# A change to a kernel

A Trainium2 kernel in raw Bass. Each change is traced through the code before it is run; then its result is given, and at the end why.

## The inputs

From the reference program:

~~~python
kernel_name = 'mk_early_fusion_embed_d1_tok_img768_r4_b027a6'
~~~

The reference program's inputs, by name, type and shape:

~~~text
x: float32 [32, 3, 84, 84]
x_txt: int32 [32, 128]
L0_tok_conv_w: float32 [192, 3, 16, 16]
L0_tok_conv_b: float32 [192]
L0_tok_pos_table: float32 [1024, 192]
L0_txt_weight: float32 [50257, 192]
L0_attn_Wq: float32 [192, 192]
L0_attn_bq: float32 [192]
L0_attn_Wk: float32 [192, 192]
L0_attn_bk: float32 [192]
L0_attn_Wv: float32 [192, 192]
L0_attn_bv: float32 [192]
L0_attn_alphas: float32 [12, 6]
L0_ffn_shared_gate: float32 [192, 384]
L0_ffn_shared_up: float32 [192, 384]
L0_ffn_shared_down: float32 [384, 192]
L0_ffn_routed_gate: float32 [3, 192, 384]
L0_ffn_routed_up: float32 [3, 192, 384]
L0_ffn_routed_down: float32 [3, 384, 192]
L0_ffn_router_w: float32 [192, 3]
L0_ffn_routing_bias: float32 [3]
~~~

## The kernel

This version passes the check below. Parts that the changes do not touch are left out, as marked.

~~~python
from contextlib import ExitStack
import concourse.bass as bass
from concourse import mybir
ALU = mybir.AluOpType
ACT = mybir.ActivationFunctionType
F32 = mybir.dt.float32
F32R = mybir.dt.float32r
BF16 = mybir.dt.bfloat16
I32 = mybir.dt.int32
AX = mybir.AxisListType.X
P = 128
B = 32
NB = 4
G = B // NB
TXT = 128
IMG = 25
S = TXT + IMG
PAD = 160
COLS = NB * PAD
T = NB + 1
D = 192
HEADS = 12
HD = D // HEADS
QUADS = HEADS // 4
KCONV = 6
QKC = 2 * D // P
E = 4
CH = 3
EC = E * CH
HALF = COLS // 2
NORD = 6
LEVELS = 1024.0
QMIN, QMAX = -127.0, 126.0
ROUND = 12582912.0
EPS = 1e-5
C_QK, C_V, C_R, C_GU = 0, 2 * D, 3 * D, 3 * D + 4
WCOLS = 3664
WPIECE = WCOLS // 8
PROD_Q = [0, 1, 0, 1, 2, 0]
PROD_K = [0, 1, 1, 0, 0, 2]
BIAS0 = 6 * HD
MAX0 = 126
BIAS_Q2 = [0, 1, 0]
class Count:
    def __init__(self, handle, per):
        self.handle, self.per = handle, per
    def wait(self, eng, g, k=None):
        eng.wait_ge(self.handle, g * self.per + (self.per if k is None else k))
def build(nc, a):
    ctx = ExitStack()
    with ctx:
        def sb(name, shape, dt=F32):
            return ctx.enter_context(nc.sbuf_tensor(name, shape, dt))
        def sem(name):
            return ctx.enter_context(nc.semaphore(name))
        def count(name, per):
            return Count(sem(name), per)
        ps = ctx.enter_context(nc.psum_tensor("ps", [P, 8, 512], F32))
        w_hi = sb("w_hi", [P, 2, WCOLS], F32R)
        w_lo = sb("w_lo", [P, 2, WCOLS], F32R)
        w_down = sb("w_down", [P, EC, D])
        w_conv = sb("w_conv", [P, KCONV, D])
        ident = sb("ident", [P, P])
        pos_bias = sb("pos_bias", [P, D])
        v_bias = sb("v_bias", [P, D])
        qk_bias = sb("qk_bias", [P, QKC])
        r_bias = sb("r_bias", [P, T, 3])
        token_ids = sb("token_ids", [P, NB], I32)
        patches = sb("patches", [P, KCONV, P])
        tok = sb("tok", [P, T, D])
        h1 = sb("h1", [P, T, D])
        h2 = sb("h2", [P, T, D])
        xn = [sb(f"xn{i}", [P, T, 2 * P]) for i in (1, 2)]
        ctx_n = sb("ctx_n", [P, D])
        v_all = ctx_n[:]
        stats = sb("stats", [P, 2, T, 6])
        mv = sb("mv", [P, 2, T, 2])
        var_eps = sb("var_eps", [P, 2, T])
        rstd = sb("rstd", [P, 2, T])
        minus_half = sb("minus_half", [P, T])
        eps = sb("eps", [P, T])
        x1t = sb("x1t", [P, 3, COLS], F32R)
        x2t = sb("x2t", [P, 3, COLS], F32R)
        qk_parts = sb("qk_parts", [P, QKC, 3, COLS], BF16)
        q_stack = sb("q_stack", [P, HEADS, COLS], BF16)
        k_stack = sb("k_stack", [P, HEADS, COLS], BF16)
        v_txt = sb("v_txt", [P, NB, HEADS, 32])
        v_img = sb("v_img", [P, NB, QUADS, 32])
        pick = sb("pick", [P, NB, 32])
        mx = sb("mx", [P, P])
        NM = NB * HEADS + NB * QUADS
        neg_max = sb("neg_max", [NM, 2, P], BF16)
        hid = sb("hid", [P, EC, COLS])
        flat = hid[:].rearrange("p e c -> p (e c)")
        prob_t = [flat[:, i * 4 * S:(i + 1) * 4 * S].rearrange("p (h c) -> p h c", h=4) for i in range(2)]
        prob_i = [flat[:, (8 + i) * S:(9 + i) * S] for i in range(2)]
        pos_in = flat[:, 3700:3700 + D]
        CT0 = EC // 2 * COLS - NB * QUADS * P
        ctxt = flat[:, CT0:CT0 + NB * QUADS * P].rearrange("p (b t c) -> p b t c", b=NB, t=QUADS)
        w_stage = [flat[:, i * 2 * WPIECE:(i + 1) * 2 * WPIECE].rearrange("p (k c) -> p k c", k=2) for i in range(4)]
        qk_rest_txt = sb("qk_rest_txt", [P, NB, TXT])
        qk_rest_img = sb("qk_rest_img", [P, NB, IMG])
        ctxi = sb("ctxi", [P, QUADS, P])
        rsum = sb("rsum", [P, HEADS])
        th = sb("th", [P, 2, HALF])
        hg = sb("hg", [P, 2, HALF])
        rt = sb("rt", [P, 8, T, 3])
        logits = sb("logits", [4, T * P])
        alpha_t = flat[0:NORD, 4580:4580 + HEADS]
        cheb = flat[0:NORD, 4600:4600 + NORD * S]
        q_tab = flat[0:HEADS, 5600:5600 + 3 * NORD * PAD // 2].bitcast(BF16).rearrange("h (n c) -> h n c", c=PAD)
        q_tab_rest = h2[0:HEADS].rearrange("h t d -> h (t d)")[:, 0:NORD * S]
        w_loaded = [sem(f"w_loaded{i}") for i in range(4)]
        w_high, w_split = sem("w_high"), sem("w_split")
        small_loaded, late_loaded, down_loaded, consts_ready, tab_ready, tab_stored = (sem(n) for n in ("small_loaded", "late_loaded", "down_loaded", "consts_ready", "tab_ready", "tab_stored"))
        tab_loaded, tab_mm, tab_part, tables_in, k_tail_in, pos_ready = sem("tab_loaded"), sem("tab_mm"), sem("tab_part"), sem("tables_in"), sem("k_tail_in"), sem("pos_ready")
        ids_in, patches_in, emb_in = count("ids_in", 16), count("patches_in", 16), count("emb_in", 16 * NB)
        conv_done = count("conv_done", 1)
        quant, img_tokens = count("quant", 1), count("img_tokens", 1)
        q_a, q_b, clear_done, eps_ready, passed = count("q_a", 1), count("q_b", 1), sem("clear_done"), sem("eps_ready"), sem("passed")
        ln_stat, ln_mv, ln_eps, rstd_ready = ([count(f"{n}{k}", T) for k in (1, 2)] for n in ("ln_stat", "ln_mv", "ln_eps", "rstd_ready"))
        tok_kept, v_biased = count("tok_kept", 1), count("v_biased", 1)
        xn1_normed = count("xn1_normed", T)
        xn1_done, x1t_done, x1_high, x1_split = count("xn1_done", T), count("x1t_done", T), count("x1_high", T), count("x1_split", T)
        xn2_done, x2t_done, x2_high, x2_split = count("xn2_done", T), count("x2t_done", T), count("x2_high", T), count("x2_split", T)
        qk_done, qk_high, qk_sub, qk_mid, qk_low = (count(n, 2 * QKC) for n in ("qk_done", "qk_high", "qk_sub", "qk_mid", "qk_low"))
        nm_stored = count("nm_stored", 16 * 3)
        parts_stored, stacks_in = count("parts_stored", 16 * 4), count("stacks_in", 16 * 9)
        v_mm, v_all_done, v_txt_done, v_img_mm, v_img_done = count("v_mm", NB + 1), count("v_all_done", 1), count("v_txt_done", NB), count("v_img_mm", 1), count("v_img_done", 1)
        s1_done, max_done = count("s1_done", NB * QUADS), count("max_done", NB * QUADS)
        mt_done, nm_high, nm_done = count("mt_done", 1), count("nm_high", 1), count("nm_done", 1)
        nm_in = [count(f"nm_in{b}", 16) for b in range(NB)]
        s2_done, exp_done, pv_done, pv_copied = (count(n, NB * QUADS) for n in ("s2_done", "exp_done", "pv_done", "pv_copied"))
        ct_done, ct_recip, ct_norm, added = count("ct_done", T), count("ct_recip", T), count("ct_norm", T), count("added", T)
        r_copied, r_turned = count("r_copied", 1), count("r_turned", 1)
        r_mm, r_z, r_exp, r_step, gates_ready = count("r_mm", 1), count("r_z", 1), count("r_exp", 1), count("r_step", 8), count("gates_ready", 1)
        gu_done, tanh_done, hg_done, hid_done = count("gu_done", 4 * EC), count("tanh_done", 2 * EC), count("hg_done", 2 * EC), count("hid_done", 2 * EC)
        down_done, comb_done, out_stored = count("down_done", E * T), count("comb_done", E * T), count("out_stored", 16 * (1 + NB))
        parts_d = nc.dram_tensor("parts_scratch", (2, 3, D, COLS), BF16).ap()
        nm_d = nc.dram_tensor("neg_max_scratch", (2, NB, HEADS, S), BF16).ap()
        qtab_d = nc.dram_tensor("qtab_scratch", (3, NORD, HEADS, NB, PAD), BF16).ap()
        QK_BANK = [7, 6]
        GU_BANKS = [(0, 1), (3, 4), (2, 5)]
        V_BANK = [6, 4, 6, 3]
        CTX_BANK = [6, 6, 6, 6, 7]
        X2_BANK = [7, 7, 7, 7, 6]
        X1_BANK = [6, 7, 6, 7, 6]
        def between(j):
            return {0: [("ctx", 4)], 1: [("norm1", 2)], 2: [("x1", 0), ("norm1", 3)], 3: [("x1", 1), ("norm1", 4)], 4: [("x1", 2), ("norm2", 3)],
                    5: [("x1", 3), ("norm2", 4)], 6: [("x1", 4)], 7: [("x2", 3)], 8: [("x2", 4)],
                    9: [("qk", 0), ("qk", 1)], 10: [("qk", 2), ("qk", 3)], 11: [("qk", 4), ("qk", 5)],
                    13: [("router", 0)], 15: [("logits", 0), ("gates", 0)], 16: [("gates", 1)], 17: [("gates", 2)],
                    18: [("gates", 3)], 19: [("gates", 4)], 20: [("gates", 5)]}.get(j, [])
        NORMED_EARLY = 2
        def among(s):
            return {0: [("quant", 1)], 1: [("quant", 2)], 2: [("stat", 0), ("stat", 1)], 3: [("stat", 2), ("stat", 3)],
                    4: [("ctx", 0), ("stat", 4)], 5: [("mv", t) for t in range(T)],
                    6: [("norm2", 0)], 7: [("x2", 0), ("ctx", 1)], 8: [("norm1", 0)],
                    9: [("norm2", 1), ("norm1", 1)], 10: [("x2", 1), ("ctx", 2)],
                    12: [("norm2", 2), ("unit", E * T - 2), ("x2", 2), ("unit", E * T - 1), ("ctx", 3)]}.get(s, [])
        FIRST = 2 * T
        WITH_VALUES = FIRST + 4
        SLOT = [1, 2, 5, 9]
        def unit(u, tail=False):
            v = u % FIRST
            if u < FIRST:
                bank = 6 + v % 2
            elif tail:
                bank = 2 + v % 2
            else:
                bank = 2 if u < WITH_VALUES - 1 else 7 if u < WITH_VALUES + len(SLOT) else 5 if u == E * T - 2 else 2
            return v // 2, v % 2 + 2 * (u // FIRST), bank
        def unit_after(s):
            return [WITH_VALUES + i for i in range(len(SLOT)) if SLOT[i] == s]
        PV_BANK = [5, 2]
        out_g = a["out"].rearrange("(g b) s d -> g b s d", b=NB)
        def qk_source(i):
            if i % 2 == 0:
                return ps[:, QK_BANK[i % 2], 0:NB * TXT].rearrange("p (b c) -> p b c", b=NB)
            return ps[:, QK_BANK[i % 2], 0:NB * 32].rearrange("p (b c) -> p b c", b=NB)[:, :, 0:IMG]
        def qk_part(i, k):
            c = slice(0, TXT) if i % 2 == 0 else slice(TXT, S)
            return qk_parts[:, i // 2, k].rearrange("p (b c) -> p b c", b=NB)[:, :, c]
        def qk_rest_of(i):
            return qk_rest_txt[:] if i % 2 == 0 else qk_rest_img[:]
        def pass_waits(eng):
            eng.sem_inc(passed, 1)
        block = ctx.enter_context(nc.Block())
        @block.sync
        def _(sp):
            def load_tokens(n):
                if not (isinstance(n, int) and n == 0):
                    emb_in.wait(sp, n - 1)
                    pass_waits(sp)
                    conv_done.wait(sp, n - 1)
                    pass_waits(sp)
                sp.dma_start(token_ids[:], a["ids"][n]).then_inc(ids_in.handle, 16)
                sp.dma_start(patches[:], a["patches"][n]).then_inc(patches_in.handle, 16)
            SHARES = [(0, 0, P, 0, 0), (1, 0, D - P, 0, P), (1, D - P, P, 1, 0), (2, 0, P, 1, 2 * P - D)]
            def load_product(stack, qk, i, parts):
                sp.dma_start(stack[HD * i:HD * (i + len(parts))].rearrange("r h c -> r (h c)"),
                             parts_d[qk, parts[0]:parts[-1] + 1].rearrange("s (d h) c -> (s d) (h c)", d=HD)
                             ).then_inc(stacks_in.handle, 16)
# ... lines 204 to 236 left out
            def store_out(n):
                comb_done.wait(sp, n, FIRST + 2 * NB)
                pass_waits(sp)
                sp.dma_start(out_g[n, :, IMG:S, :].rearrange("b s d -> s b d"), h2[:, 0:NB, :]
                             ).then_inc(out_stored.handle, 16)
                comb_done.wait(sp, n)
                pass_waits(sp)
                for b in range(NB):
                    sp.dma_start(out_g[n, b, 0:IMG, :], h2[32 * b:32 * b + IMG, NB, :]
                                 ).then_inc(out_stored.handle, 16)
# ... lines 247 to 276 left out
            def group(g, first=False, left=2):
                load_neg_max(g)
                if left > 1:
                    load_tokens(g + 2)
                if not first:
                    store_out(g - 1)
                if left:
                    exchange(g + 1)
# ... lines 285 to 293 left out
        def _(pool):
# ... lines 295 to 297 left out
            def gather(n):
                ids_in.wait(pool, n)
                if not (isinstance(n, int) and n == 0):
                    tok_kept.wait(pool, n - 1)
                    pass_waits(pool)
                    xn1_done.wait(pool, n - 1)
                pass_waits(pool)
                for b in range(NB):
                    nc.gpsimd.indirect_dma_start(
                        out=tok[:, b, :], out_offset=None, in_=a["table"],
                        in_offset=bass.IndirectOffsetOnAxis(ap=token_ids[:, b:b + 1], axis=0),
                    ).then_inc(emb_in.handle, 16)
            def add_v_bias(n):
                tok_kept.wait(pool, n)
                nc.gpsimd.tensor_tensor(h1[:], h1[:], v_bias[:].unsqueeze(1).broadcast_to([P, T, D]), ALU.add
                                        ).then_inc(v_biased.handle, 1)
            def inv_std(n, k, t0, t1):
                ln_mv[k].wait(pool, n, t1)
                nc.gpsimd.tensor_tensor(var_eps[:, k, t0:t1], mv[:, k, t0:t1, 1], eps[:, t0:t1], ALU.add
                                        ).then_inc(ln_eps[k].handle, t1 - t0)
                ln_eps[k].wait(pool, n, t1)
                nc.gpsimd.tensor_tensor(rstd[:, k, t0:t1], var_eps[:, k, t0:t1], minus_half[:, t0:t1], ALU.pow
                                        ).then_inc(rstd_ready[k].handle, t1 - t0)
            def low_parts(n):
                for i in range(2 * QKC):
                    qk_mid.wait(pool, n, i + 1)
                    nc.gpsimd.tensor_tensor(qk_part(i, 2), qk_rest_of(i), qk_part(i, 1), ALU.subtract
                                            ).then_inc(qk_low.handle, 1)
# ... lines 326 to 329 left out
            def group(g, left=1):
                if left:
                    gather(g + 1)
                add_v_bias(g)
                inv_std(g, 1, 0, 1)
                if left:
                    inv_std(g + 1, 0, 0, T)
                inv_std(g, 1, 1, 2)
                inv_std(g, 1, 2, 3)
                inv_std(g, 1, 3, T)
                if left:
                    low_parts(g + 1)
# ... lines 342 to 346 left out
        def _(act):
            def high_x(n, t, done, high, xt, bank):
                done.wait(act, n, t + 1)
                nc.scalar.activation(xt[:, 0:2, P * t:P * (t + 1)],
                                     ps[:, bank, 0:2 * P].rearrange("p (k c) -> p k c", k=2), ACT.Copy
                                     ).then_inc(high.handle, 1)
            def twice(n, t):
                xn1_normed.wait(act, n, t + 1)
                nc.scalar.activation(xn[0][:, t, D:2 * P], xn[0][:, t, P:D], ACT.Copy).then_inc(xn1_done.handle, 1)
            def keep_tokens(n):
                if not (isinstance(n, int) and n == 0):
                    comb_done.wait(act, n - 1, FIRST - 1)
                quant.wait(act, n)
                img_tokens.wait(act, n)
                nc.scalar.activation(h1[:], tok[:], ACT.Copy).then_inc(tok_kept.handle, 1)
            def high_qk(n, i):
                if i == 0:
                    parts_stored.wait(act, n, 0)
                qk_done.wait(act, n, i + 1)
                nc.scalar.activation(qk_part(i, 0), qk_source(i), ACT.Identity, bias=qk_bias[:, i // 2:i // 2 + 1]
                                     ).then_inc(qk_high.handle, 1)
            def exps(g, s):
                bank = 3 * (s % 2)
                s2_done.wait(act, g, s + 1)
                if s >= 2:
                    pv_done.wait(act, g, s - 1)
                nc.scalar.activation(prob_t[s % 2].rearrange("p (k h) c -> p k (h c)", k=2),
                                     ps[:, bank:bank + 2, 0:2 * S], ACT.Exp, scale=0.25)
                nc.scalar.activation(prob_i[s % 2], ps[:, bank, 2 * S:3 * S], ACT.Exp, scale=0.25
                                     ).then_inc(exp_done.handle, 1)
            def copy_logits(g):
                r_mm.wait(act, g)
                nc.scalar.activation(logits[:, 0:NB * TXT], ps[0:4, 6, 0:NB * TXT], ACT.Copy)
                nc.scalar.activation(logits[:, NB * TXT:T * P], ps[0:4, 7, 0:P], ACT.Copy).then_inc(r_copied.handle, 1)
            def router_exp(g):
                r_z.wait(act, g)
                nc.scalar.activation(rt[:, 1], rt[:, 0], ACT.Exp, scale=-1.0).then_inc(r_exp.handle, 1)
            def tanh(g, j):
                gu_done.wait(act, g, 2 * j + 1)
                if j >= 2:
                    hg_done.wait(act, g, j - 1)
                nc.scalar.activation(th[:, j % 2], ps[:, GU_BANKS[j % 3][0], 0:HALF], ACT.Tanh, scale=0.5
                                     ).then_inc(tanh_done.handle, 1)
            def neg_high(g):
                mt_done.wait(act, g)
                nc.scalar.activation(neg_max[:, 0], ps[0:NM, 5, 0:P], ACT.Copy, scale=-1.0
                                     ).then_inc(nm_high.handle, 1)
            def high_weights(i):
                act.wait_ge(w_loaded[i % 4], 16 * (i // 4 + 1))
                nc.scalar.activation(w_hi[:, :, WPIECE * i:WPIECE * (i + 1)], w_stage[i % 4], ACT.Copy
                                     ).then_inc(w_high, 1)
            for i in range(4):
                high_weights(i)
            for t in range(T):
                twice(0, t)
            for t in range(T):
                high_x(0, t, x1t_done, x1_high, x1t, X1_BANK[t])
            act.wait_ge(small_loaded, 16 * 5)
            act.wait_ge(consts_ready, 1)
            for i in range(2 * QKC):
                high_qk(0, i)
            for i in range(4, 8):
                high_weights(i)
            def values(g, batches):
                for b in batches:
                    v_mm.wait(act, g, b + 2)
                    nc.scalar.activation(v_txt[:, b, :, 0:HD], ps[:, V_BANK[b], 0:D].rearrange("p (h d) -> p h d", d=HD), ACT.Copy
                                         ).then_inc(v_txt_done.handle, 1)
            def img_values(g):
                added.wait(act, g, 0)
                v_mm.wait(act, g, 1)
                nc.scalar.activation(v_all, ps[:, 7, 0:D], ACT.Copy).then_inc(v_all_done.handle, 1)
            def group(g, first=False, left=1):
                keep_tokens(g)
                img_values(g)
                values(g, [0, 1])
                neg_high(g)
                values(g, [2, 3])
                if first:
                    act.wait_ge(w_split, 8)
                for s in range(NB * QUADS + 1):
                    if s < NB * QUADS:
                        exps(g, s)
                    for what, t in among(s):
                        if what == "x2":
                            high_x(g, t, x2t_done, x2_high, x2t, X2_BANK[t])
                if left:
                    for t in range(NORMED_EARLY):
                        twice(g + 1, t)
                for j in range(2 * EC):
                    tanh(g, j)
                    for what, i in between(j - 1):
                        if what == "norm1" and left:
                            twice(g + 1, i)
                    for what, i in between(j):
                        if what == "x2":
                            high_x(g, i, x2t_done, x2_high, x2t, X2_BANK[i])
                        if what == "router":
                            copy_logits(g)
                        if what == "logits":
                            router_exp(g)
                        if what == "x1" and left:
                            high_x(g + 1, i, x1t_done, x1_high, x1t, X1_BANK[i])
                        if what == "qk" and left:
                            high_qk(g + 1, i)
            group(0, first=True)
            with act.Fori(1, G - 1) as g:
                group(g)
            group(G - 1, left=0)
        @block.vector
        def _(dve):
            v = nc.vector
            def quantise(n, step):
                e = tok[:, 0:NB]
                if step == 0:
                    emb_in.wait(dve, n)
                    v.tensor_scalar(e, e, LEVELS, QMIN, ALU.mult, ALU.max).then_inc(q_a.handle, 1)
                if step == 1:
                    q_a.wait(dve, n)
                    v.tensor_scalar(e, e, QMAX, ROUND, ALU.min, ALU.add).then_inc(q_b.handle, 1)
                if step == 2:
                    q_b.wait(dve, n)
                    v.tensor_scalar(e, e, ROUND, 1.0 / LEVELS, ALU.subtract, ALU.mult).then_inc(quant.handle, 1)
                if step == 3:
                    conv_done.wait(dve, n)
                    if not (isinstance(n, int) and n == 0):
                        tok_kept.wait(dve, n - 1)
                    v.tensor_tensor(tok[:, NB], ps[:, 4, 0:D], pos_bias[:], ALU.add).then_inc(img_tokens.handle, 1)
            def stat(n, k, t, src):
                v.bn_stats(stats[:, k, t], src[:, t]).then_inc(ln_stat[k].handle, 1)
            def mean_var(n, k, t):
                ln_stat[k].wait(dve, n, t + 1)
                pass_waits(dve)
                v.bn_aggr(mv[:, k, t], stats[:, k, t]).then_inc(ln_mv[k].handle, 1)
            def norm(n, k, t, src, done):
                rstd_ready[k].wait(dve, n, t + 1)
                if not (isinstance(n, int) and n == 0):
                    (x2t_done if k else x1t_done).wait(dve, n - 1, t + 1)
                m, r = mv[:, k, t, 0:1], rstd[:, k, t:t + 1]
                ins = v.tensor_scalar(xn[k][:, t, 0:D], src[:, t], m, r, ALU.subtract, ALU.mult)
                if k:
                    ins = v.tensor_scalar(xn[k][:, t, D:2 * P], src[:, t, P:D], m, r, ALU.subtract, ALU.mult)
                ins.then_inc(done.handle, 1)
            def split_x(n, t, high, split, xt, bank):
                high.wait(dve, n, t + 1)
                src, c = ps[:, bank, 0:2 * P], slice(P * t, P * (t + 1))
                v.tensor_tensor(xt[:, 2, c], src[:, 0:P], xt[:, 0, c].bitcast(F32), ALU.subtract)
                v.tensor_tensor(xt[64:P, 1, c], src[64:P, P:2 * P], xt[64:P, 1, c].bitcast(F32), ALU.subtract
                                ).then_inc(split.handle, 1)
            def split_qk(n, i):
                qk_high.wait(dve, n, i + 1)
                if i >= 2:
                    qk_low.wait(dve, n, i - 1)
                v.scalar_tensor_tensor(qk_rest_of(i), qk_source(i), qk_bias[:, i // 2:i // 2 + 1], qk_part(i, 0),
                                       ALU.add, ALU.subtract).then_inc(qk_sub.handle, 1)
                qk_sub.wait(dve, n, i + 1)
                v.tensor_copy(qk_part(i, 1), qk_rest_of(i)).then_inc(qk_mid.handle, 1)
            def values(g):
                v_img_mm.wait(dve, g)
                v.tensor_copy(v_img[:, :, :, 0:HD], ps[:, 7, 0:D].rearrange("p (b t d) -> p b t d", b=NB, d=HD)
                              ).then_inc(v_img_done.handle, 1)
            def maxima(g, s):
                b, t, bank = s // QUADS, s % QUADS, 2 * (s % 2)
                s1_done.wait(dve, g, s + 1)
                c = HEADS * b + 4 * t
                v.tensor_reduce(mx[:, c:c + 4].rearrange("p (k h) -> p k h", k=2),
                                ps[:, bank:bank + 2, 0:2 * S].rearrange("p k (h c) -> p k h c", h=2), AX, ALU.max)
                c = NB * HEADS + QUADS * b + t
                v.tensor_reduce(mx[:, c:c + 1], ps[:, bank, 2 * S:3 * S], AX, ALU.max).then_inc(max_done.handle, 1)
            def neg_low(g):
                nm_high.wait(dve, g)
                v.scalar_tensor_tensor(neg_max[:, 1], ps[0:NM, 5, 0:P], -1.0, neg_max[:, 0],
                                       ALU.mult, ALU.subtract).then_inc(nm_done.handle, 1)
            def copy_ctx(g, s):
                b, t, bank = s // QUADS, s % QUADS, PV_BANK[s % 2]
                pv_done.wait(dve, g, s + 1)
                v.tensor_copy(ctxt[:, b, t], ps[:, bank, 0:TXT])
                v.tensor_copy(ctxi[:, t, 32 * b:32 * b + IMG], ps[:, bank, TXT:S]).then_inc(pv_copied.handle, 1)
            def add_ctx(g, t):
                c = ps[:, CTX_BANK[t], 0:HEADS * 32].rearrange("p (h d) -> p h d", d=32)
                ct_done.wait(dve, g, t + 1)
                v.reciprocal(rsum[:], c[:, :, HD]).then_inc(ct_recip.handle, 1)
                ct_recip.wait(dve, g, t + 1)
                v.tensor_tensor(ctx_n[:].rearrange("p (h d) -> p h d", d=HD), c[:, :, 0:HD],
                                rsum[:].unsqueeze(2).broadcast_to([P, HEADS, HD]), ALU.mult
                                ).then_inc(ct_norm.handle, 1)
                ct_norm.wait(dve, g, t + 1)
                if t == 0:
                    v_biased.wait(dve, g)
                v.tensor_tensor(h1[:, t], ctx_n[:], h1[:, t], ALU.add).then_inc(added.handle, 1)
                added.wait(dve, g, t + 1)
                stat(g, 1, t, h1)
                mean_var(g, 1, t)
            def gates(g, k):
                z, e, p, keep, w, tmp = rt[:, 0], rt[:, 1], rt[:, 2], rt[:, 3], rt[:, 4], rt[:, 5]
                if k == 0:
                    r_turned.wait(dve, g)
                    v.tensor_tensor(z, ps[:, 6, 0:4 * T].rearrange("p (t e) -> p t e", e=4)[:, :, 0:3], r_bias[:], ALU.add
                                    ).then_inc(r_z.handle, 1)
                if k == 1:
                    r_exp.wait(dve, g)
                    v.tensor_scalar(e, e, 1.0, None, ALU.add).then_inc(r_step.handle, 1)
                    r_step.wait(dve, g, 1)
                    v.reciprocal(p, e).then_inc(r_step.handle, 1)
                if k == 2:
                    r_step.wait(dve, g, 2)
                    v.tensor_tensor(tmp[:, :, 0], p[:, :, 0], p[:, :, 1], ALU.is_ge)
                    v.tensor_tensor(tmp[:, :, 1], p[:, :, 0], p[:, :, 2], ALU.is_ge)
                    v.tensor_tensor(tmp[:, :, 2], p[:, :, 1], p[:, :, 2], ALU.is_ge).then_inc(r_step.handle, 1)
                if k == 3:
                    r_step.wait(dve, g, 3)
                    v.tensor_tensor(keep[:, :, 0], tmp[:, :, 0], tmp[:, :, 1], ALU.max)
                    v.tensor_tensor(keep[:, :, 2], tmp[:, :, 1], tmp[:, :, 2], ALU.min)
                    v.tensor_scalar(rt[:, 6, :, 0], tmp[:, :, 0], -1.0, 1.0, ALU.mult, ALU.add).then_inc(r_step.handle, 1)
                    r_step.wait(dve, g, 4)
                    v.tensor_tensor(keep[:, :, 1], rt[:, 6, :, 0], tmp[:, :, 2], ALU.max)
                    v.tensor_scalar(keep[:, :, 2], keep[:, :, 2], -1.0, 1.0, ALU.mult, ALU.add).then_inc(r_step.handle, 1)
                if k == 4:
                    r_step.wait(dve, g, 5)
                    v.tensor_tensor(w, keep, p, ALU.mult).then_inc(r_step.handle, 1)
                    r_step.wait(dve, g, 6)
                    v.tensor_reduce(rt[:, 6, :, 1], w, AX, ALU.add).then_inc(r_step.handle, 1)
                if k == 5:
                    r_step.wait(dve, g, 7)
                    v.reciprocal(rt[:, 6, :, 2], rt[:, 6, :, 1]).then_inc(r_step.handle, 1)
                    r_step.wait(dve, g, 8)
                    v.scalar_tensor_tensor(rt[:, 7], w, 0.5, rt[:, 6, :, 2].unsqueeze(2).broadcast_to([P, T, 3]),
                                           ALU.mult, ALU.mult).then_inc(gates_ready.handle, 1)
            def hidden(g, j):
                hf, ec = j // EC, j % EC
                bg, bu = GU_BANKS[j % 3]
                tanh_done.wait(dve, g, j + 1)
                v.scalar_tensor_tensor(hg[:, j % 2], th[:, j % 2], 1.0, ps[:, bg, 0:HALF], ALU.add, ALU.mult
                                       ).then_inc(hg_done.handle, 1)
                hg_done.wait(dve, g, j + 1)
                gu_done.wait(dve, g, 2 * j + 2)
                v.tensor_tensor(hid[:, ec, HALF * hf:HALF * (hf + 1)], hg[:, j % 2], ps[:, bu, 0:HALF], ALU.mult
                                ).then_inc(hid_done.handle, 1)
            def combine(n, u, tail=False):
                t, e, bank = unit(u, tail)
                if u == 0:
                    out_stored.wait(dve, n, 0)
                down_done.wait(dve, n, u + 1)
                if e:
                    comb_done.wait(dve, n, u)
                v.scalar_tensor_tensor(h2[:, t], ps[:, bank, 0:D], rt[:, 7, t, e - 1:e] if e else 0.5,
                                       h2[:, t] if e else h1[:, t], ALU.mult, ALU.add).then_inc(comb_done.handle, 1)
            def low_weights(i):
                dve.wait_ge(w_high, i + 1)
                c = slice(WPIECE * i, WPIECE * (i + 1))
                v.tensor_tensor(w_lo[:, :, c], w_stage[i % 4], w_hi[:, :, c].bitcast(F32), ALU.subtract
                                ).then_inc(w_split, 1)
            v.memset(q_tab[:, :, S:PAD], 0.0)
            v.memset(q_stack[BIAS0:P].rearrange("p h (b c) -> p (h b) c", c=PAD)[:, :, S:PAD], 0.0)
            v.memset(qk_parts[:].rearrange("p t s (b c) -> p (t s b) c", c=PAD)[:, :, S:PAD], 0.0)
            dve.wait_ge(tab_mm, 1)
            tab = ps[0:HEADS, 6:8, 0:NORD * S // 2].rearrange("h k (n c) -> h k n c", c=S)
            part = [q_tab[:, NORD * i:NORD * (i + 1), 0:S].rearrange("h (k n) c -> h k n c", k=2) for i in range(3)]
            rest = q_tab_rest.rearrange("h (k n c) -> h k n c", k=2, c=S)
            v.tensor_copy(part[0], tab).then_inc(tab_part, 1)
            dve.wait_ge(tab_part, 1)
            v.tensor_tensor(rest, tab, part[0], ALU.subtract).then_inc(tab_part, 1)
            dve.wait_ge(tab_part, 2)
            v.tensor_copy(part[1], rest).then_inc(tab_part, 1)
            dve.wait_ge(tab_part, 3)
            v.tensor_tensor(part[2], rest, part[1], ALU.subtract).then_inc(tab_ready, 1)
            dve.wait_ge(small_loaded, 16 * 5)
            v.tensor_tensor(pos_bias[:], pos_bias[:], pos_in, ALU.add).then_inc(pos_ready, 1)
            dve.wait_ge(pos_ready, 1)
            for k in range(4):
                quantise(0, k)
            quant.wait(dve, 0)
            img_tokens.wait(dve, 0)
            for t in range(T):
                stat(0, 0, t, tok)
            for t in range(T):
                mean_var(0, 0, t)
            v.memset(mx[:], 0.0)
            v.memset(v_txt[:, :, :, HD:32], 0.0)
            v.memset(v_img[:, :, :, HD:32], 0.0)
            v.memset(ctxi[:], 1.0).then_inc(clear_done, 1)
            dve.wait_ge(clear_done, 1)
            v.memset(v_txt[:, :, :, HD:HD + 1], 1.0)
            for q in range(4):
                rows = slice(32 * q, 32 * q + IMG)
                ins = v.memset(v_img[rows, :, :, HD:HD + 1], 1.0)
            ins.then_inc(consts_ready, 1)
            dve.wait_ge(consts_ready, 1)
            low_weights(0)
            for t in range(T):
                norm(0, 0, t, tok, xn1_normed)
            for t in range(T):
                split_x(0, t, x1_high, x1_split, x1t, X1_BANK[t])
            for i in range(2 * QKC):
                split_qk(0, i)
                if i % 2:
                    low_weights(1 + i // 2)
            dve.wait_ge(late_loaded, 16 * 3)
            def group(g, first=False, left=1):
                if not first:
                    combine(g - 1, 0)
                for s in range(NB * QUADS):
                    maxima(g, s)
                    if not first and s < FIRST - 1:
                        combine(g - 1, s + 1)
                neg_low(g)
                values(g)
                if first:
                    for i in range(4, 8):
                        low_weights(i)
                for i in range(4):
                    if left and i == 2:
                        quantise(g + 1, 3)
                    if not first:
                        combine(g - 1, FIRST + i)
                if left:
                    quantise(g + 1, 0)
                def event(what, i):
                    if what == "ctx":
                        add_ctx(g, i)
                    if what == "norm2":
                        norm(g, 1, i, h1, xn2_done)
                    if what == "x2":
                        split_x(g, i, x2_high, x2_split, x2t, X2_BANK[i])
                    if what == "gates":
                        gates(g, i)
                    if what == "unit" and not first:
                        combine(g - 1, i)
                    if left:
                        if what == "quant":
                            quantise(g + 1, i)
                        if what == "stat":
                            if i == 0:
                                quant.wait(dve, g + 1)
                                img_tokens.wait(dve, g + 1)
                            stat(g + 1, 0, i, tok)
                        if what == "mv":
                            mean_var(g + 1, 0, i)
                        if what == "norm1":
                            norm(g + 1, 0, i, tok, xn1_normed)
                        if what == "x1":
                            split_x(g + 1, i, x1_high, x1_split, x1t, X1_BANK[i])
                        if what == "qk":
                            split_qk(g + 1, i)
                for s in range(NB * QUADS + 1):
                    if not first:
                        for u in unit_after(s):
                            combine(g - 1, u)
                    if s:
                        copy_ctx(g, s - 1)
                    for what, i in among(s):
                        event(what, i)
                for j in range(2 * EC):
                    hidden(g, j)
                    for what, i in between(j):
                        event(what, i)
            group(0, first=True)
            with dve.Fori(1, G - 1) as g:
                group(g)
            group(G - 1, left=0)
            for u in range(E * T):
                combine(G - 1, u, tail=True)
        @block.tensor
        def _(pe):
            mm = nc.tensor.matmul
            def split_mm(out, w, x, lhs_is_x):
                passes = ((w_hi, 0, 0), (w_hi, 0, 2), (w_lo, 0, 0), (w_hi, 1, 1), (w_lo, 1, 1))
                for i, (wt, wk, xk) in enumerate(passes):
                    l, r = wt[:, wk, w], x(xk)
                    if lhs_is_x:
                        l, r = r, l
                    ins = mm(out, l, r, start=(i == 0), stop=(i == 4))
                return ins
            def conv(n):
                patches_in.wait(pe, n)
                for c in range(KCONV):
                    ins = mm(ps[:, 4, 0:D], patches[:, c], w_conv[:, c], start=(c == 0), stop=(c == KCONV - 1))
                ins.then_inc(conv_done.handle, 1)
            def turn(n, t, x, xn_done, done, bank):
                xn_done.wait(pe, n, t + 1)
                nc.tensor.transpose(ps[:, bank, 0:P], x[:, t, 0:P], ident[:])
                nc.tensor.transpose(ps[:, bank, P:2 * P], x[:, t, P:2 * P], ident[:]).then_inc(done.handle, 1)
            def turn_x1(n, t):
                if t >= 2:
                    x1_split.wait(pe, n, t - 1)
                turn(n, t, xn[0], xn1_done, x1t_done, X1_BANK[t])
            def qk(n, i):
                c = slice(0, NB * TXT) if i % 2 == 0 else slice(NB * TXT, T * P)
                at = C_QK + P * (i // 2)
                if i >= 2:
                    qk_sub.wait(pe, n, i - 1)
                split_mm(ps[:, QK_BANK[i % 2], 0:c.stop - c.start], slice(at, at + P),
                         lambda k: x1t[:, k, c], False).then_inc(qk_done.handle, 1)
            def values_all(g):
                img = slice(NB * TXT, T * P)
                split_mm(ps[:, 7, 0:D], slice(C_V, C_V + D), lambda k: x1t[:, k, img], True).then_inc(v_mm.handle, 1)
            def values(g, b):
                if b == 2:
                    v_txt_done.wait(pe, g, 1)
                split_mm(ps[:, V_BANK[b], 0:D], slice(C_V, C_V + D), lambda k: x1t[:, k, P * b:P * (b + 1)], True
                         ).then_inc(v_mm.handle, 1)
            def pick_img_values(g):
                v_all_done.wait(pe, g)
                for i in range(4):
                    for b in range(NB):
                        c = QUADS * HD * b
                        ins = mm(ps[32 * i:32 * i + 32, 7, c:c + QUADS * HD].rearrange("p (t d) -> p t d", d=HD),
                                 pick[:, b], v_all.rearrange("p (t q d) -> p q t d", q=4, d=HD)[:, i],
                                 start=True, stop=True)
                ins.then_inc(v_img_mm.handle, 1)
            def scores(left, right, rows, b, t, bank, done):
                c = PAD * b
                for i in range(4):
                    mm(ps[:, bank + i // 2, S * (i % 2):S * (i % 2 + 1)], left[rows, 4 * t + i, c:c + TXT],
                       right[rows, 4 * t + i, c:c + S], start=True, stop=True)
                for i in range(4):
                    ins = mm(ps[32 * i:32 * i + 32, bank, 2 * S:3 * S], left[rows, 4 * t + i, c + TXT:c + PAD],
                             right[rows, 4 * t + i, c:c + S], start=True, stop=True)
                ins.then_inc(done.handle, 1)
            def scores_by_query(g, s):
                if s >= 2:
                    max_done.wait(pe, g, s - 1)
                scores(q_stack, k_stack, slice(0, MAX0), s // QUADS, s % QUADS, 2 * (s % 2), s1_done)
            def scores_by_key(g, s):
                if s % QUADS == 0:
                    nm_in[s // QUADS].wait(pe, g)
                if s >= 2:
                    exp_done.wait(pe, g, s - 1)
                scores(k_stack, q_stack, slice(0, P), s // QUADS, s % QUADS, 3 * (s % 2), s2_done)
            def context(g, s):
                b, t = s // QUADS, s % QUADS
                exp_done.wait(pe, g, s + 1)
                bank = PV_BANK[s % 2]
                if s >= 2:
                    pv_copied.wait(pe, g, s - 1)
# ... lines 782 to 788 left out
            def turn_ctx(g, t):
                pv_copied.wait(pe, g, QUADS * min(t + 1, NB))
                if t == NB:
                    x2_split.wait(pe, g, 3)
                elif t:
                    added.wait(pe, g, t)
                for k in range(QUADS):
                    src = ctxt[:, t, k] if t < NB else ctxi[:, k]
                    ins = nc.tensor.transpose(ps[:, CTX_BANK[t], P * k:P * (k + 1)], src, ident[:])
                ins.then_inc(ct_done.handle, 1)
            def turn_x2(g, t, first, left):
                if 0 < t < 3:
                    x2_split.wait(pe, g, t)
                if t < 3 and not first:
                    comb_done.wait(pe, g - 1, WITH_VALUES + len([s for s in SLOT if s < [7, 10, 12][t]]))
                if t >= 3 and left:
                    x1_split.wait(pe, g + 1, t + 1)
                turn(g, t, xn[1], xn2_done, x2t_done, X2_BANK[t])
            def router(g, left):
                x2_split.wait(pe, g)
                if left:
                    qk_sub.wait(pe, g + 1)
                for bank, c in ((6, slice(0, NB * TXT)), (7, slice(NB * TXT, T * P))):
                    ins = split_mm(ps[0:4, bank, 0:c.stop - c.start], slice(C_R, C_R + 4), lambda k: x2t[:, k, c], False)
                ins.then_inc(r_mm.handle, 1)
            def turn_logits(g):
                r_copied.wait(pe, g)
                pass_waits(pe)
                for t in range(T):
                    ins = nc.tensor.transpose(ps[:, 6, 4 * t:4 * t + 4], logits[:, P * t:P * (t + 1)], ident[0:4, 0:4])
                ins.then_inc(r_turned.handle, 1)
            def gate_up(g, j):
                hf, ec = j // EC, j % EC
                if j == 0:
                    x2_split.wait(pe, g, 3)
                if j == EC:
                    x2_split.wait(pe, g)
                if j >= 3:
                    hid_done.wait(pe, g, j - 2)
                for k in range(2):
                    c = C_GU + 2 * P * ec + P * k
                    split_mm(ps[:, GU_BANKS[j % 3][k], 0:HALF], slice(c, c + P),
                             lambda x: x2t[:, x, HALF * hf:HALF * (hf + 1)], False).then_inc(gu_done.handle, 1)
            def down(n, u, tail=False):
                t, e, bank = unit(u, tail)
                if u == 0:
                    hid_done.wait(pe, n, EC + EC // 2)
                if u == FIRST:
                    hid_done.wait(pe, n)
                if u >= 2:
                    comb_done.wait(pe, n, u if u > FIRST and u != WITH_VALUES - 1 and not tail else u - 1)
                for c in range(CH):
                    ins = mm(ps[:, bank, 0:D], hid[:, CH * e + c, P * t:P * (t + 1)], w_down[:, CH * e + c],
                             start=(c == 0), stop=(c == CH - 1))
                ins.then_inc(down_done.handle, 1)
# ... lines 844 to 859 left out
            def group(g, first=False, left=1):
                if not first:
# ... lines 862 to 864 left out
                    down(g - 1, 1)
                    hid_done.wait(pe, g - 1)
                stacks_in.wait(pe, g)
                for s in range(NB * QUADS):
# ... lines 869 to 896 left out
                v_txt_done.wait(pe, g)
                def event(what, i):
                    if what == "ctx":
                        turn_ctx(g, i)
                    if what == "x2":
                        turn_x2(g, i, first, left)
                    if what == "router":
                        router(g, left)
                    if what == "logits":
                        turn_logits(g)
                    if what == "unit" and not first:
                        pv_copied.wait(pe, g, NB * QUADS - (i < E * T - 1))
                        down(g - 1, i)
                    if left:
                        if what == "x1":
                            if i < 2:
                                added.wait(pe, g, i + 4)
                            turn_x1(g + 1, i)
                        if what == "qk":
                            if i == 0:
                                x1_split.wait(pe, g + 1)
                            if i < 2:
                                x2_split.wait(pe, g, i + 4)
                            qk(g + 1, i)
                for s in range(NB * QUADS + 1):
# ... lines 922 to 932 left out
                    for what, i in among(s):
                        event(what, i)
                if first:
                    pe.wait_ge(w_split, 8)
                    pe.wait_ge(down_loaded, 16)
                for j in range(2 * EC):
                    if j == 2 and not first:
                        comb_done.wait(pe, g - 1)
                    gate_up(g, j)
                    for what, i in between(j):
                        event(what, i)
            group(0, first=True)
            with pe.Fori(1, G - 1) as g:
# ... lines 946 to 951 left out
    def orders(x):
        t = [np.ones_like(x), x]
        while len(t) < NORD:
            t.append(2 * x * t[-1] - t[-2])
        return np.stack(t)
# ... lines 957 to 965 left out
def kernel(**inputs):
# ... lines 967 to 1032 left out
    aps = {k: nc.dram_tensor("in_" + k, x.shape, mybir.dt.from_np(x.dtype), kind="ExternalInput").ap() for k, x in arrays.items()}
    aps["out"] = nc.dram_tensor("out", (B, S, D), F32, kind="ExternalOutput").ap()
# ... lines 1035 to 1038 left out
~~~

## The check

Each version is built for the chip and then run in the instruction-level simulator with its race detector on. The run must end, and the outputs must be finite and agree with the reference within bounds. A version can fail by a data race, a semaphore race, a deadlock, NaN or inf, wrong values, a read of memory that it has not written, or a refusal by the build. The simulator fills memory that was never written with NaN and refuses most reads of bytes that still belong to an earlier tile. The race detector takes semaphore waits and drains, with what follows from them, as order. Queue order serves between TensorE's matmuls and transposes, except in the row-tile case below; on another engine it does not order a compute instruction's write after an earlier compute instruction's read, whatever the distance. It also counts as data races, when nothing orders them, two engines on one PSUM bank and 32-partition quadrant, reads included; two matmuls from different row tiles of one tiling mode into one bank and quadrant; and two Pool instructions in which different Q7 cores both read or both write the same 16 partitions, the cores being counted from each operand's start partition. A wait on an engine's compute instruction covers its earlier compute instructions. Most reads of SBUF or PSUM bytes last written under another tensor's name are refused, padding included.

## Change 1, to the kernel above

~~~diff
--- before.py
+++ after.py
@@ -103,7 +103,7 @@
         ctxi = sb("ctxi", [P, QUADS, P])
         rsum = sb("rsum", [P, HEADS])
         th = sb("th", [P, 2, HALF])
-        hg = sb("hg", [P, 2, HALF])
+        hg = sb("hg", [P, 3, HALF])
         rt = sb("rt", [P, 8, T, 3])
         logits = sb("logits", [4, T * P])
         alpha_t = flat[0:NORD, 4580:4580 + HEADS]
@@ -572,15 +572,17 @@
                     r_step.wait(dve, g, 8)
                     v.scalar_tensor_tensor(rt[:, 7], w, 0.5, rt[:, 6, :, 2].unsqueeze(2).broadcast_to([P, T, 3]),
                                            ALU.mult, ALU.mult).then_inc(gates_ready.handle, 1)
+            def gated(g, j):
+                if j >= 3:
+                    hid_done.wait(dve, g, j - 2)
+                tanh_done.wait(dve, g, j + 1)
+                v.scalar_tensor_tensor(hg[:, j % 3], th[:, j % 2], 1.0, ps[:, GU_BANKS[j % 3][0], 0:HALF], ALU.add, ALU.mult
+                                       ).then_inc(hg_done.handle, 1)
             def hidden(g, j):
                 hf, ec = j // EC, j % EC
-                bg, bu = GU_BANKS[j % 3]
-                tanh_done.wait(dve, g, j + 1)
-                v.scalar_tensor_tensor(hg[:, j % 2], th[:, j % 2], 1.0, ps[:, bg, 0:HALF], ALU.add, ALU.mult
-                                       ).then_inc(hg_done.handle, 1)
                 hg_done.wait(dve, g, j + 1)
                 gu_done.wait(dve, g, 2 * j + 2)
-                v.tensor_tensor(hid[:, ec, HALF * hf:HALF * (hf + 1)], hg[:, j % 2], ps[:, bu, 0:HALF], ALU.mult
+                v.tensor_tensor(hid[:, ec, HALF * hf:HALF * (hf + 1)], hg[:, j % 3], ps[:, GU_BANKS[j % 3][1], 0:HALF], ALU.mult
                                 ).then_inc(hid_done.handle, 1)
             def combine(n, u, tail=False):
                 t, e, bank = unit(u, tail)
@@ -696,10 +698,13 @@
                         copy_ctx(g, s - 1)
                     for what, i in among(s):
                         event(what, i)
-                for j in range(2 * EC):
-                    hidden(g, j)
-                    for what, i in between(j):
-                        event(what, i)
+                for j in range(2 * EC + 1):
+                    if j < 2 * EC:
+                        gated(g, j)
+                    if j:
+                        hidden(g, j - 1)
+                        for what, i in between(j - 1):
+                            event(what, i)
             group(0, first=True)
             with dve.Fori(1, G - 1) as g:
                 group(g)
~~~

### Trace

1. The diff, hunk by hunk.
 - `hg` grows from `[P, 2, HALF]` to `[P, 3, HALF]` in SBUF; HALF is 320, so 1280 bytes more per partition.
 - `gated(g, j)` is new: it waits on `hid_done` and `tanh_done`, reads `th[:, j % 2]` and gate bank `GU_BANKS[j % 3][0]`, writes `hg[:, j % 3]` and increments `hg_done`. `hidden` keeps the second multiply, reading `hg[:, j % 3]` and `GU_BANKS[j % 3][1]`.
 - The vector loop runs `2 * EC + 1` = 25 trips: `gated(g, j)`, then `hidden(g, j - 1)` and the events of `between(j - 1)`.

2. Space. Bytes per partition before the change:
 - The weights w_hi, w_lo, w_down and w_conv take 29312 + 29312 + 9216 + 4608 = 72448.
 - ident through patches add 512 + 768 + 768 + 12 + 60 + 16 + 3072, giving 77656.
 - tok, h1, h2, the two xn and ctx_n add 11520 + 10240 + 768, giving 100184; the statistics add 440, giving 100624.
 - x1t, x2t, qk_parts and the two stacks add 15360 + 11520 + 30720, giving 158224.
 - v_txt, v_img, pick, mx and neg_max add 6144 + 1536 + 512 + 512 + 512, giving 167440; hid adds 30720, giving 198160.
 - qk_rest, ctxi, rsum, th, hg, rt and logits add 2448 + 1536 + 48 + 2560 + 2560 + 480 + 2560, giving 210352.
 With 1280 more the sum is 211632. The Trainium skill's SBUF page gives about 208 KiB usable on trn2, so about 1,200 bytes remain. Padding of the few odd-sized tensors to 32 bytes would cost under 200. It fits.

3. Buffer `hg`. Does `gated(3)` overwrite slot 0 while `hidden(0)` still reads it? `hid_done.wait(dve, g, j - 2)` asks for 1 at j=3, which is `hidden(0)`; at j=23 it asks for 21, which is `hidden(20)`, the last user of slot 2. On the queue `hidden(j - 3)` was issued in trip j-2, before this wait. Across groups, `gated(g+1, 0..2)` follows many DVE waits; the `copy_ctx` path follows PE work that waited on `hid_done` of the earlier group (`hid_done.wait(pe, g - 1)` before the scores). Closed.

4. Buffer `th` and the gate banks. `tanh(j)` waits `hg_done.wait(act, g, j - 1)`, so `gated(j - 2)` has finished reading slot j % 2. `gate_up(j)` waits `hid_done` at j-2, so `hidden(j - 3)` is complete; that wait also covers the earlier `gated(j - 3)` on the same engine. `gated(j)` reads its gate bank after `tanh_done` j+1, so ACT's read of that bank is over. PE is then writing the up bank of the pair, a different bank. Operands remain one PSUM and one SBUF tensor each. No fault there.

5. The loop order is the larger change. DVE now issues gated(0), gated(1), hidden(0), between(0), gated(2), hidden(1), between(1), and so on. So the events of `between(j)` stand behind `gated(j + 1)`, which needs `tanh(j + 1)` on ACT, which needs the first half of `gate_up(j + 1)` on PE. The question for each trip: do PE or ACT, before those instructions, wait on a DVE event of `between(j)`?

6. PE, early trips. After gate_up(0), `turn_ctx(g, 4)` waits pv_copied 12 and x2_split 3, both from the earlier loop. After gate_up(3), `added` at 5 comes from DVE between(0), which is behind gated(1) only. After gate_up(4), `turn_x1` with t=2 waits x1_split 1, from DVE between(2), behind gated(3). After gate_up(6), x1_split 3 is from between(4), behind gated(5). None requires a later gate_up.

7. PE, middle trips. After gate_up(8), x1_split 5 comes from between(6), behind gated(7). After gate_up(9), `x2_split` at 5 comes from between(8), behind gated(9), whose matmuls are already issued. After gate_up(10), qk_sub 1 and 2 come from between(9), behind gated(10). After gate_up(13), `router` needs qk_sub 6, from between(11), behind gated(12). PE can go on.

8. ACT, the same test. After `tanh(j)`, `twice` of between(j-1) needs DVE's norm1, which stands behind gated(j), hence behind a tanh already issued. `high_x` and `high_qk` wait on PE's `x1t_done`, `x2t_done` and `qk_done`. `copy_logits` after tanh(13) waits `r_mm`, from PE. These close.

9. The remaining ACT event is at j=15: `between(15)` is `[("logits", 0), ("gates", 0)]`. After `tanh(g, 15)`, ACT runs `router_exp(g)`, whose first line is `r_z.wait(act, g)`. In group 0 this needs r_z at 1. The only increment is in `gates(g, 0)` on DVE: `v.tensor_tensor(z, ...).then_inc(r_z.handle, 1)`.

10. Where does DVE stand? Trip 15: gated(15) meets tanh_done 16, hidden(14) runs, between(14) is empty. Trip 16 begins with `gated(g, 16)`: `hid_done` at 14 is met, then `tanh_done.wait(dve, g, 17)`. Count 17 is produced by `tanh(g, 16)`, which ACT issues only after leaving `router_exp`. `hidden(15)` and `gates(g, 0)` come after gated(16) on DVE.
 So ACT waits for r_z = 1 ahead of tanh(16), and DVE waits for tanh_done = 17 ahead of the instruction that raises r_z. Each engine's own stream holds the other's producer behind the wait.

11. Can another engine break the circle? PE's `turn_logits` raises r_turned, but DVE does not reach its wait. No other printed line raises r_z or tanh_done. In the old order hidden(15) was followed directly by gates 0, before tanh_done 17 was asked for. The circle has no dependence on `left` or `first`, so it closes in group 0.

12. Weighing: the slot rotation, banks, operands and space close. The r_z and tanh_done circle is certain on every schedule and comes in the first group, before any output is stored. The forecast is a deadlock between ACT and DVE at trip 16 of the gate loop.

Verdict before the run: it deadlocks (chance of passing: 2 in 100).

### Result

The version deadlocked.

~~~text
DeadlockException: Deadlock detected!
simulate(): machine quiescent with 42 timeline(s) still parked — deadlock:
  core 0 I-170: parked on SemWait { wait: SyncWait { sync_type: semaphore, id: 164, ant_name: Some("nm_high"), wait_mode: sem_ge_reg, wait_value: None, wait_reg: Some("SP_tmp_167") }, receive_overhead_ns: 0 }
  core 0 I-1761: parked on SemWait { wait: SyncWait { sync_type: semaphore, id: 186, ant_name: Some("tanh_done"), wait_mode: sem_ge_imm, wait_value: Some(17), wait_reg: None }, receive_overhead_ns: 7 }
  core 0 I-3795: parked on SemWait { wait: SyncWait { sync_type: semaphore, id: 188, ant_name: Some("hid_done"), wait_mode: sem_ge_imm, wait_value: Some(16), wait_reg: None }, receive_overhead_ns: 29 }
~~~

## Trying a fix

Step 10 found this circle. The message's `tanh_done` at 17 is DVE's wait in `gated(g, 16)`; `hid_done` at 16 fits PE in `gate_up(g, 18)`, and the `nm_high` line, with an SP register, is likely a victim. Only `router_exp` stands too early, so ACT should run it after `tanh(g, 16)`.

~~~diff
--- before.py
+++ after.py
@@ -439,4 +439,6 @@
                         if what == "norm1" and left:
                             twice(g + 1, i)
+                        if what == "logits":
+                            router_exp(g)
                     for what, i in between(j):
                         if what == "x2":
@@ -444,6 +446,4 @@
                         if what == "router":
                             copy_logits(g)
-                        if what == "logits":
-                            router_exp(g)
                         if what == "x1" and left:
                             high_x(g + 1, i, x1t_done, x1_high, x1t, X1_BANK[i])
~~~

ACT now issues `tanh(g, 16)` before it waits for `r_z`, so `gated(g, 16)`, `hidden(g, 15)` and `gates(g, 0)` can run. `router_exp` still precedes `tanh(g, 17)`, while `gates(g, 1)` follows `gated(g, 17)`, so its `r_exp` wait is met. No count or buffer changes; the other printed ACT events wait on PE or on an event behind a tanh already issued, and `high_qk(g + 1, 0)` also on `parts_stored` at the count of the groups before. The remaining risk is a race in left-out lines that the deadlock hid. Chance of passing: 91 in 100.

The patched version passed the check.

The pass confirms that the circle is gone and that the three slots of `hg`, the space and the skewed loop hold in the simulator; the patched version was not run on a chip. The patch cures the fault. It gives up `router_exp` ahead of `tanh(g, 16)` on ACT. DVE could instead issue `gates(g, 0)` before `gated(g, 16)` and leave `hidden(g, 15)` after it, since `gates(g, 0)` reads nothing that `hidden(g, 15)` writes; that order was not run. What the cause says of the `nm_high` line is a guess at left-out lines.

## Why change 1 failed

The deciding rule comes from the code: each in-order engine stream holds the other's producer behind a wait. The passing kernel was safe because `hidden(15)` and `gates(g, 0)` came before DVE asked for the seventeenth tanh. The Trainium skill's hang page names an unsatisfiable set of semaphore waits as a cause of hangs, so a chip would hang too (not run).

The trace in hindsight. Steps 9 and 10 decided it, and they hold on printed lines. Recounted: the space sum is 210352 + 1280 = 211632, leaving about 1,200 of about 212,800; the slot waits at j = 3 and 23 ask for 1 and 21; PE's waits in steps 6 and 7 are met. The patched version, which keeps the three slots of `hg`, passed the simulator, so the space and slot findings hold there. Step 3's path across groups runs through left-out lines, where `pv_done` is raised. The trace did not name the PE wait at 16, a consequence only.

To carry over. When one engine's loop is skewed so that the next trip's wait comes before this trip's events, check each of those events for one that another engine waits on before producing what the skewed wait needs.
